# A change to a kernel

A Trainium2 kernel in Tile for eight cores. Each change is traced through the code before it is run; then its result is given, and at the end why.

## The inputs

From the reference program:

~~~python
kernel_name = 'mk_xattn_ffn_d1_seqx_r8_f20e63'
~~~

The reference program's inputs, by name, type and shape, before any split over the cores:

~~~text
x: bfloat16 [16, 128, 256]
fside_S2_0: bfloat16 [128]
ctx_2048: bfloat16 [16, 128, 256]
L0_xattn_k: bfloat16 [16, 256]
L0_ffn_w_gate: bfloat16 [256, 8]
L0_ffn_w1: bfloat16 [8, 256, 512]
L0_ffn_w3: bfloat16 [8, 256, 512]
L0_ffn_w2: bfloat16 [8, 512, 256]
~~~

## The kernel

This version passes the check below.

~~~python
import numpy as np
import ml_dtypes
from concourse import mybir
import concourse.bass as bass
from concourse.libnrt import PhysicalAddress, logical_to_physical_core_id
from concourse.kernels.custom_comms.operand import get_peer_info
F32 = mybir.dt.float32
BF = mybir.dt.bfloat16
ALU = mybir.AluOpType
AF = mybir.ActivationFunctionType
CORES = ("core_a", "core_b", "hbm")
EPS = 1e-5
C = 64
def input_shard_spec():
    return {
        "x": (None, CORES, None),
        "ctx_2048": (None, CORES, None),
        "fside_S2_0": (CORES,),
        "L0_xattn_k": (CORES, None),
    }
def phys_of(arm, q):
    lg = arm.logical - arm.logical % 8 + q
    return PhysicalAddress.from_phys(logical_to_physical_core_id(lg, arm.node_id_4), node_id=arm.node_id_4)
def const_table():
    t = np.zeros((128, 128 * 4 + 64 + 8), np.float32)
    p = np.arange(128)[:, None]
    m = np.arange(128)[None, :]
    t[:, 0:128] = p == m
    t[:, 128:256] = p + m == 127
    t[:, 256:384] = (p % 16) == (m % 16)
    t[:, 384:512] = p <= m
    t[:, 512:576] = np.arange(1, 65)[None, :]
    t[:, 576:584] = -2e-7 * np.arange(8)[None, :]
    return t.astype(ml_dtypes.bfloat16)
def kernel(tc, ins, outs):
    nc = tc.nc
    x, ctx, kk, bias = ins["x"], ins["ctx_2048"], ins["L0_xattn_k"], ins["fside_S2_0"]
    wg, w1, w3, w2 = ins["L0_ffn_w_gate"], ins["L0_ffn_w1"], ins["L0_ffn_w3"], ins["L0_ffn_w2"]
    out = outs[0]
    V = nc.vector
    ctab = nc.inline_tensor(const_table())
    zero = nc.inline_tensor(np.zeros((2, 128), ml_dtypes.bfloat16))
    with (
        tc.sbuf_pool(name="const", bufs=1) as cp,
        tc.sbuf_pool(name="work", bufs=2) as wp,
        tc.tile_pool(name="dr", bufs=1, space=bass.MemoryType.DRAM) as dp,
        tc.psum_pool(name="pbig", bufs=4) as pbig,
        tc.psum_pool(name="pt", bufs=2) as pt,
        tc.psum_pool(name="pacc", bufs=1) as pacc,
    ):
        pad = dp.tile([2, 384], BF, name="pad")
        ct = cp.tile([128, 584], BF, name="ct")
        sk = cp.tile([128, 2], BF, name="sk")
        wgs = cp.tile([128, 2, 8], BF, name="wgs")
        xs = [cp.tile([128, 256], BF, name="xs%d" % h) for h in range(2)]
        cs = [cp.tile([128, 256], BF, name="cs%d" % h) for h in range(2)]
        def rows(t, h):
            return t[:, h * 8:(h + 1) * 8, :].rearrange("b i l -> i b l")
        nc.scalar.dma_start(out=pad[:, 128:384], in_=kk[:, :])
        nc.sync.dma_start(out=xs[0][:], in_=rows(x, 0))
        nc.gpsimd.dma_start(out=pad[:, 0:128], in_=zero[:, :])
        nc.scalar.dma_start(out=cs[0][:], in_=rows(ctx, 0))
        nc.sync.dma_start(out=xs[1][:], in_=rows(x, 1))
        nc.sync.dma_start(out=ct[:, 0:256], in_=ctab[:, 0:256])
        nc.gpsimd.dma_start(out=cs[1][:], in_=rows(ctx, 1))
        nc.gpsimd.dma_start(out=ct[:, 256:584], in_=ctab[:, 256:584])
        nc.gpsimd.dma_start(out=wgs[:], in_=wg[:, :].rearrange("(k p) e -> p k e", p=128))
        for h in range(2):
            nc.gpsimd.dma_start(out=sk[:, h:h + 1], in_=bias[h * 8:h * 8 + 8].unsqueeze(1).unsqueeze(2).to_broadcast([8, 16, 1]))
        warm = cp.tile([128, 512], BF, name="warm")
        V.memset(warm[:].bitcast(mybir.dt.uint32), 0)
        epsb = cp.tile([128, 1], F32, name="epsb")
        V.memset(epsb[:], EPS)
        ones = cp.tile([128, 128], BF, name="ones")
        V.memset(ones[:], 1.0 / 256)
        rcv = [cp.tile([128, 8, 256], BF, name="rcv%d" % h) for h in range(2)]
        V.memset(rcv[0][:].bitcast(mybir.dt.uint32), 0)
        nc.gpsimd.memset(rcv[1][:].bitcast(mybir.dt.uint32), 0)
        with tc.collective(replica_groups=[list(range(8))], shared_outs=[rcv[0][:], rcv[1][:]], sems=2) as cc, tc.manual_schedule():
            body(tc, nc, cp, wp, dp, pbig, pt, pacc, rcv, cc, ctab, pad, ct, sk, wgs, xs, cs, warm, epsb, ones,
                 w1, w3, w2, out)
def body(tc, nc, cp, wp, dp, pbig, pt, pacc, rcv, cc, ctab, pad, ct, sk, wgs, xs, cs, warm, epsb, ones, w1, w3, w2, out):
    V, S, T, G, D = nc.vector, nc.scalar, nc.tensor, nc.gpsimd, nc.sync
    gt = [cp.tile([128, 256], BF, name="gt%d" % h) for h in range(2)]
    gn = [cp.tile([128, 256], BF, name="gn%d" % h) for h in range(2)]
    w1s = [cp.tile([128, 2, 2, 512], BF, name="w1s%d" % q) for q in range(4)]
    w3s = [cp.tile([128, 2, 2, 512], BF, name="w3s%d" % q) for q in range(4)]
    w2s = [cp.tile([128, 2, 4, 256], BF, name="w2s%d" % q) for q in range(4)]
    def load_w(q):
        D.dma_start(out=w1s[q][:], in_=w1[2 * q:2 * q + 2].rearrange("e (k p) i -> p e k i", p=128))
        D.dma_start(out=w3s[q][:], in_=w3[2 * q:2 * q + 2].rearrange("e (k p) i -> p e k i", p=128))
        D.dma_start(out=w2s[q][:], in_=w2[2 * q:2 * q + 2].rearrange("e (k p) i -> p e k i", p=128))
    for h in range(2):
        p0 = pad[:]
        D.dma_start(out=gt[h][:], in_=bass.AP(p0.tensor, p0.offset + h * 384 + 1, [[1, 128], [1, 256]]))
    for q in range(4):
        load_w(q)
    S.preload_act_table_set("natural_log_exp_and_others")
    ident = ct[:, 0:128]
    flipm = ct[:, 128:256]
    bmask = ct[:, 256:384]
    tri = ct[:, 384:512]
    iota1 = ct[:, 512:576]
    tie = ct[:, 576:584]
    skf = cp.tile([128, 2], F32, name="skf")
    mh = [cp.tile([128, 128], BF, name="mh%d" % h) for h in range(2)]
    acc = [pacc.tile([128, 512], F32, name="acc%d" % h) for h in range(2)]
    res = [cp.tile([128, 256], F32, name="res%d" % h) for h in range(2)]
    xn = [cp.tile([128, 256], BF, name="xn%d" % h) for h in range(2)]
    P = [[cp.tile([128, 2, C], BF, name="P%d%d" % (h, q)) for q in range(4)] for h in range(2)]
    PTs = [cp.tile([128, 4, 128], BF, name="PTs%d" % h) for h in range(2)]
    wgh = cp.tile([128, 2, 2, 8], BF, name="wgh")
    z = [dict(), dict()]
    def warmup(n):
        wt = pbig.tile([128, 512], F32, name="wt", tag="big")
        for i in range(n):
            T.matmul(wt[:], warm[:, 0:128], warm[:], start=True, stop=True)
    def ln_stats(h):
        st = wp.tile([128, 6], F32, name="st")
        mv = wp.tile([128, 2], F32, name="mv")
        rs = wp.tile([128, 1], F32, name="rs")
        V.bn_stats(st[:], xs[h][:])
        V.bn_aggr(mv[:], st[:])
        S.activation(rs[:], mv[:, 1:2], AF.Ln, bias=epsb[:])
        S.activation(rs[:], rs[:], AF.Exp, scale=-0.5)
        z[h].update(mv=mv, rs=rs)
    def ln_apply(h):
        v = cp.tile([128, 256], BF, name="v%d" % h)
        V.tensor_scalar(out=v[:], in0=xs[h][:], scalar1=z[h]["mv"][:, 0:1], scalar2=z[h]["rs"][:, 0:1], op0=ALU.subtract, op1=ALU.mult)
        z[h]["v"] = v
    def trans(h, src, name, evac):
        tp = pt.tile([128, 2, 128], BF, name="tp", tag="t")
        for s in range(2):
            T.transpose(tp[:, s, :], src[:, s * 128:(s + 1) * 128], ident)
        o = cp.tile([128, 2, 128], BF, name="%s%d" % (name, h))
        evac(o[:], tp[:])
        z[h][name] = o
    def toeplitz(h, evac):
        gp = pt.tile([128, 256], F32, name="gp", tag="t")
        T.matmul(gp[:], flipm, gt[h][:], start=True, stop=True)
        evac(gn[h][:], gp[:])
    def gate_prep():
        gm = pt.tile([128, 8], F32, name="gm", tag="t")
        for s in range(2):
            T.matmul(gm[:], ones[:], wgs[:, s, :], start=s == 0, stop=s == 1)
        wf = wp.tile([128, 2, 8], F32, name="wf")
        V.tensor_tensor(out=wf[:], in0=wgs[:], in1=gm[:].unsqueeze(1).to_broadcast([128, 2, 8]), op=ALU.subtract)
        V.tensor_scalar(out=wf[:], in0=wf[:], scalar1=1.0 / 30.0, scalar2=None, op0=ALU.mult)
        G.tensor_copy(wgh[:, 0], wf[:])
        G.tensor_tensor(out=wgh[:, 1], in0=wf[:], in1=wgh[:, 0], op=ALU.subtract)
    def kvm(h, s):
        kv = cp.tile([128, 8, 8, 16], BF, name="kv%d%d" % (h, s))
        V.tensor_tensor(
            out=kv[:],
            in0=z[h]["vT"][:, s, :].rearrange("p (i b) -> p i b", i=8).unsqueeze(2).to_broadcast([128, 8, 8, 16]),
            in1=z[h]["cT"][:, s, :].rearrange("p (j b) -> p j b", j=8).unsqueeze(1).to_broadcast([128, 8, 8, 16]),
            op=ALU.mult)
        z[h]["kv%d" % s] = kv
    def vxm(h):
        vx = wp.tile([128, 256], BF, name="vx")
        V.tensor_tensor(out=vx[:], in0=z[h]["v"][:], in1=cs[h][:], op=ALU.mult)
        z[h]["vx"] = vx
    def upm(h):
        up = pt.tile([128, 256], F32, name="up", tag="t")
        T.matmul(up[:], mh[h][:], z[h]["vx"][:], start=True, stop=True)
        z[h]["up"] = up
    def pum(h):
        pu = wp.tile([128, 256], BF, name="pu")
        V.tensor_tensor(out=pu[:], in0=z[h]["up"][:], in1=cs[h][:], op=ALU.mult)
        z[h]["pu"] = pu
    def resid(h):
        T.matmul(acc[h][:, 0:256], ident, xs[h][:], start=True, stop=False)
    def skipsum(h):
        T.matmul(acc[h][:, 0:256], ident, z[h]["pu"][:], start=False, stop=False)
    def conv(h, s, c):
        y = pbig.tile([128, 4, 8, 16], F32, name="y", tag="big")
        def sl(t):
            return z[h]["kv%d" % t][:, 4 * c:4 * c + 4].rearrange("p i j b -> p (i j b)")
        yo = y[:].rearrange("p i j b -> p (i j b)")
        if s == 0:
            T.matmul(yo, gn[h][:, 0:128], sl(0), start=True, stop=True)
        else:
            T.matmul(yo, gn[h][:, 128:256], sl(0), start=True, stop=False)
            T.matmul(yo, gn[h][:, 0:128], sl(1), start=False, stop=True)
        z[h]["y%d%d" % (s, c)] = y
    def ycopy(h, s, c):
        yb = wp.tile([128, 4, 8, 16], BF, name="yb", bufs=4)
        S.copy(yb[:], z[h]["y%d%d" % (s, c)][:])
        z[h]["y%d%d" % (s, c)] = yb
    def prod(h, s, c):
        src = z[h]["y%d%d" % (s, c)]
        pr = wp.tile([128, 4, 8, 16], BF, name="pr", bufs=4)
        V.tensor_tensor(
            out=pr[:], in0=src[:],
            in1=z[h]["cT"][:, s, c * 64:(c + 1) * 64].rearrange("p (i b) -> p i b", i=4).unsqueeze(2).to_broadcast([128, 4, 8, 16]),
            op=ALU.mult)
        z[h]["pr%d%d" % (s, c)] = pr
    def isum(h, s, c, last=False):
        pr = z[h]["pr%d%d" % (s, c)]
        for i in range(4):
            T.matmul(acc[h][:, s * 128:(s + 1) * 128], pr[:, i].rearrange("p j b -> p (j b)"), ident, start=False, stop=last and i == 3)
    def r_stats(h):
        sb = wp.tile([128, 256], BF, name="sb")
        S.copy(sb[:], acc[h][:, 0:256])
        st = wp.tile([128, 6], F32, name="st2")
        mv = wp.tile([128, 2], F32, name="mv2")
        V.bn_stats(st[:], acc[h][:, 0:256])
        V.bn_aggr(mv[:], st[:])
        z[h].update(sb=sb, mv2=mv)
    def r_trans(h):
        trans(h, z[h]["sb"], "sT", S.copy)
    def r_logits(h):
        lg = pt.tile([128, 8], F32, name="lg", tag="t")
        for s in range(2):
            for u in range(2):
                T.matmul(lg[:], z[h]["sT"][:, s, :], wgh[:, u, s, :], start=s == 0 and u == 0, stop=s == 1 and u == 1)
        z[h]["lg"] = lg
    def r_top(h):
        mv, lg = z[h]["mv2"], z[h]["lg"]
        I32 = mybir.dt.int32
        ve, nv, y0, a1, y1, a2, y2 = [wp.tile([128, 1], F32, name="nw%d" % i) for i in range(7)]
        nr, m8, t = [wp.tile([128, 8], F32, name="rt%d" % i) for i in range(3)]
        mask = wp.tile([128, 8], BF, name="mask")
        key = wp.tile([128, 8], BF, name="key")
        cum = pt.tile([128, 8], F32, name="cum", tag="t")
        V.tensor_scalar(out=ve[:], in0=mv[:, 1:2], scalar1=EPS, scalar2=None, op0=ALU.add)
        V.tensor_scalar(out=nv[:], in0=mv[:, 1:2], scalar1=EPS, scalar2=-0.5, op0=ALU.add, op1=ALU.mult)
        V.tensor_scalar(out=y0[:].bitcast(I32), in0=ve[:].bitcast(I32), scalar1=-0.5, scalar2=float(0x5F3759DF), op0=ALU.mult, op1=ALU.add)
        V.scalar_tensor_tensor(out=a1[:], in0=y0[:], scalar=nv[:, 0:1], in1=y0[:], op0=ALU.mult, op1=ALU.mult)
        V.scalar_tensor_tensor(out=nr[:], in0=lg[:], scalar=y0[:, 0:1], in1=tie, op0=ALU.mult, op1=ALU.add)
        V.scalar_tensor_tensor(out=y1[:], in0=a1[:], scalar=1.5008909, in1=y0[:], op0=ALU.add, op1=ALU.mult)
        V.max(m8[:], nr[:])
        V.scalar_tensor_tensor(out=a2[:], in0=y1[:], scalar=nv[:, 0:1], in1=y1[:], op0=ALU.mult, op1=ALU.mult)
        V.tensor_scalar(out=mask[:], in0=nr[:], scalar1=m8[:, 1:2], scalar2=None, op0=ALU.is_ge)
        T.matmul(cum[:], tri, mask[:], start=True, stop=True)
        V.scalar_tensor_tensor(out=y2[:], in0=a2[:], scalar=1.5000006, in1=y1[:], op0=ALU.add, op1=ALU.mult)
        S.activation(t[:], lg[:], AF.Tanh, scale=y2[:, 0:1])
        V.tensor_scalar(out=xn[h][:], in0=acc[h][:, 0:256], scalar1=mv[:, 0:1], scalar2=y2[:, 0:1], op0=ALU.subtract, op1=ALU.mult)
        V.tensor_tensor(out=key[:], in0=cum[:], in1=mask[:], op=ALU.mult)
        z[h].update(t=t, key=key)
    def r_P(h, q):
        V.tensor_tensor(
            out=P[h][q][:],
            in0=iota1.unsqueeze(1).to_broadcast([128, 2, C]),
            in1=z[h]["key"][:, 2 * q:2 * q + 2].unsqueeze(2).to_broadcast([128, 2, C]),
            op=ALU.is_equal)
    def r_w(h):
        t = z[h]["t"]
        tm, d, th, den, ed = [wp.tile([128, 8], F32, name="rw%d" % i) for i in range(5)]
        ssum = wp.tile([128, 1], F32, name="ssum")
        w = wp.tile([128, 8], BF, name="w")
        V.max(tm[:], t[:])
        G.tensor_scalar(out=d[:], in0=t[:], scalar1=tm[:, 0:1], scalar2=None, op0=ALU.subtract)
        S.activation(th[:], d[:], AF.Tanh, scale=15.0)
        G.tensor_scalar(out=den[:], in0=th[:], scalar1=-1.0, scalar2=1.0, op0=ALU.mult, op1=ALU.add)
        V.reciprocal(den[:], den[:])
        V.scalar_tensor_tensor(out=ed[:], in0=th[:], scalar=1.0, in1=den[:], op0=ALU.add, op1=ALU.mult, accum_out=ssum[:])
        V.reciprocal(ssum[:], ssum[:])
        G.tensor_scalar(out=w[:], in0=ed[:], scalar1=ssum[:, 0:1], scalar2=None, op0=ALU.mult)
        PW = [wp.tile([128, 2, C], BF, name="PW%d" % q) for q in range(4)]
        for q in range(4):
            G.tensor_tensor(out=PW[q][:], in0=P[h][q][:], in1=w[:, 2 * q:2 * q + 2].unsqueeze(2).to_broadcast([128, 2, C]), op=ALU.mult)
        z[h]["PW"] = PW
    def r_PT(h):
        ptp = pt.tile([128, 4, 128], BF, name="ptp", tag="t")
        for q in range(4):
            T.transpose(ptp[:, q, :], z[h]["PW"][q][:].rearrange("p e c -> p (e c)"), ident)
        S.copy(PTs[h][:], ptp[:])
    U = [(0, 0), (1, 0), (2, 0), (0, 1), (1, 1), (3, 0), (2, 1), (3, 1)]
    f = {}
    def gather(k):
        if k >= len(U):
            return
        q, h = U[k]
        xgp = pt.tile([128, 2, 128], F32, name="xgp", tag="t")
        for s in range(2):
            T.matmul(xgp[:, s, :], xn[h][:, s * 128:(s + 1) * 128], P[h][q][:].rearrange("p e c -> p (e c)"), start=True, stop=True)
        xg = wp.tile([128, 2, 128], BF, name="xg", bufs=3)
        S.copy(xg[:], xgp[:])
        f[k, "xg"] = xg
    def hid(k):
        if k >= len(U):
            return
        q, h = U[k]
        xg = f[k, "xg"]
        h1 = pbig.tile([128, 2, 4, C], F32, name="h1", tag="big")
        h3 = pbig.tile([128, 2, 4, C], F32, name="h3", tag="big")
        for hp, ws in ((h1, w1s[q]), (h3, w3s[q])):
            for e in range(2):
                for ib in range(4):
                    for s in range(2):
                        T.matmul(hp[:, e, ib, :], ws[:, e, s, ib * 128:(ib + 1) * 128], xg[:, s, e * C:(e + 1) * C], start=s == 0, stop=s == 1)
        sg = wp.tile([128, 2, 4, C], BF, name="sg")
        S.activation(sg[:], h1[:], AF.Silu)
        f[k, "h3"], f[k, "sg"] = h3, sg
    def gate(k):
        if (k, "hh") in f:
            return
        h3, sg = f[k, "h3"], f[k, "sg"]
        hh = wp.tile([128, 2, 4, C], BF, name="hh")
        V.tensor_tensor(out=hh[:], in0=h3[:], in1=sg[:], op=ALU.mult)
        f[k, "hh"] = hh
    def down(k):
        q, h = U[k]
        gate(k)
        hh = f[k, "hh"]
        yp = pt.tile([128, 256], F32, name="yp", tag="t")
        for ib in range(4):
            for e in range(2):
                T.matmul(yp[e * C:(e + 1) * C, :], hh[:, e, ib, :], w2s[q][:, e, ib, :], start=ib == 0, stop=ib == 3)
        ys = wp.tile([128, 256], BF, name="ys")
        V.tensor_copy(ys[:], yp[:])
        f[k, "ys"] = ys
    def scatter(k):
        if k < 0:
            return
        q, h = U[k]
        n = [u[1] for u in U[:k]].count(h)
        T.matmul(acc[h][:, 256:512], PTs[h][:, q, :], f[k, "ys"][:], start=n == 0, stop=n == 3)
        if n == 3:
            V.tensor_tensor(out=rcv[h][:, 0, :], in0=acc[h][:, 256:512], in1=res[h][:], op=ALU.add)
            send(h)
    def send(h):
        for arm in tc.SwitchCoreId(engines=[mybir.EngineType.Pool]):
            r = arm.logical % 8
            if r != 0:
                info = get_peer_info(arm.pa, phys_of(arm, 0))
                cc.remote_dma(rcv[h][:, r, :], rcv[h][:, 0, :], remote_sem=cc.sems[h], pid=info.peer_pid,
                              routing_id=info.peer_routing_id, dma_engine_mask=info.peer_dma_mask)
            else:
                cc.wait_entry_barrier(synchronizes=[])
                tot = sum(bin(get_peer_info(phys_of(arm, q), arm.pa).peer_dma_mask).count("1") for q in range(1, 8))
                cc.wait_inc(cc.sems[h], tot, acquire=[rcv[h][:]])
        D.dma_start(
            out=out[:, :, :].rearrange("b (c h j) l -> h j b c l", c=8, h=2, j=8)[h],
            in_=rcv[h][:])
    warmup(7)
    ln_stats(0)
    ln_stats(1)
    ln_apply(0)
    S.preload_act_table_set("silu_and_others")
    trans(0, cs[0], "cT", V.tensor_copy)
    trans(0, z[0]["v"], "vT", V.tensor_copy)
    kvm(0, 0)
    ln_apply(1)
    trans(1, cs[1], "cT", S.copy)
    trans(1, z[1]["v"], "vT", S.copy)
    warmup(3)
    kvm(0, 1)
    toeplitz(0, S.copy)
    toeplitz(1, S.copy)
    G.tensor_copy(skf[:], sk[:])
    for h in range(2):
        G.tensor_scalar(out=mh[h][:], in0=bmask, scalar1=skf[:, h:h + 1], scalar2=None, op0=ALU.mult)
    vxm(0)
    conv(0, 0, 0)
    conv(0, 0, 1)
    conv(0, 1, 0)
    conv(0, 1, 1)
    upm(0)
    kvm(1, 0)
    vxm(1)
    prod(0, 0, 0)
    ycopy(0, 0, 1)
    ycopy(0, 1, 0)
    ycopy(0, 1, 1)
    gate_prep()
    resid(0)
    resid(1)
    prod(0, 0, 1)
    isum(0, 0, 0)
    pum(0)
    isum(0, 0, 1)
    prod(0, 1, 0)
    skipsum(0)
    isum(0, 1, 0)
    prod(0, 1, 1)
    conv(1, 0, 0)
    isum(0, 1, 1, True)
    kvm(1, 1)
    conv(1, 0, 1)
    r_stats(0)
    r_trans(0)
    ycopy(1, 0, 0)
    conv(1, 1, 0)
    r_logits(0)
    conv(1, 1, 1)
    r_top(0)
    r_P(0, 0)
    upm(1)
    gather(0)
    ycopy(1, 0, 1)
    prod(1, 0, 0)
    prod(1, 0, 1)
    r_P(0, 1)
    ycopy(1, 1, 0)
    ycopy(1, 1, 1)
    hid(0)
    isum(1, 0, 0)
    isum(1, 0, 1)
    pum(1)
    prod(1, 1, 0)
    prod(1, 1, 1)
    gather(1)
    skipsum(1)
    isum(1, 1, 0)
    isum(1, 1, 1, True)
    r_P(0, 2)
    r_P(0, 3)
    gate(0)
    r_stats(1)
    hid(1)
    r_trans(1)
    r_w(0)
    down(0)
    r_PT(0)
    r_logits(1)
    r_top(1)
    gather(2)
    S.copy(res[0][:], acc[0][:, 0:256])
    S.copy(res[1][:], acc[1][:, 0:256])
    for q in range(2):
        r_P(1, q)
    hid(2)
    down(1)
    scatter(0)
    gather(3)
    for q in range(2, 4):
        r_P(1, q)
    r_w(1)
    hid(3)
    gather(4)
    down(2)
    scatter(1)
    r_PT(1)
    for k in range(3, 8):
        hid(k + 1)
        gather(k + 2)
        down(k)
        scatter(k - 1)
    scatter(7)
~~~

## The check

Each version is built for the chip and then run in the instruction-level simulator with its race detector on. The run must end, and the outputs must be finite and agree with the reference within bounds. A version can fail by a data race, a semaphore race, a deadlock, NaN or inf, wrong values, a read of memory that it has not written, or a refusal by the build. The simulator fills memory that was never written with NaN and refuses most reads of bytes that still belong to an earlier tile. Tile gives a tile its slot at its first write; tiles of one tag take their slots in the order in which the code first writes them, while other ready work may be reordered; a deadlock over slots is found when the kernel is built.

## Change 1, to the kernel above

~~~diff
--- before.py
+++ after.py
@@ -59,12 +59,12 @@
         nc.scalar.dma_start(out=pad[:, 128:384], in_=kk[:, :])
         nc.sync.dma_start(out=xs[0][:], in_=rows(x, 0))
         nc.gpsimd.dma_start(out=pad[:, 0:128], in_=zero[:, :])
-        nc.scalar.dma_start(out=cs[0][:], in_=rows(ctx, 0))
         nc.sync.dma_start(out=xs[1][:], in_=rows(x, 1))
-        nc.sync.dma_start(out=ct[:, 0:256], in_=ctab[:, 0:256])
-        nc.gpsimd.dma_start(out=cs[1][:], in_=rows(ctx, 1))
+        nc.gpsimd.dma_start(out=ct[:, 0:256], in_=ctab[:, 0:256])
+        nc.sync.dma_start(out=cs[0][:], in_=rows(ctx, 0))
+        nc.sync.dma_start(out=cs[1][:], in_=rows(ctx, 1))
+        nc.gpsimd.dma_start(out=wgs[:], in_=wg[:, :].rearrange("(k p) e -> p k e", p=128))
         nc.gpsimd.dma_start(out=ct[:, 256:584], in_=ctab[:, 256:584])
-        nc.gpsimd.dma_start(out=wgs[:], in_=wg[:, :].rearrange("(k p) e -> p k e", p=128))
         for h in range(2):
             nc.gpsimd.dma_start(out=sk[:, h:h + 1], in_=bias[h * 8:h * 8 + 8].unsqueeze(1).unsqueeze(2).to_broadcast([8, 16, 1]))
         warm = cp.tile([128, 512], BF, name="warm")
@@ -340,100 +340,104 @@
     ln_apply(0)
     S.preload_act_table_set("silu_and_others")
     trans(0, cs[0], "cT", V.tensor_copy)
+    warmup(1)
     trans(0, z[0]["v"], "vT", V.tensor_copy)
+    ln_apply(1)
     kvm(0, 0)
-    ln_apply(1)
     trans(1, cs[1], "cT", S.copy)
-    trans(1, z[1]["v"], "vT", S.copy)
-    warmup(3)
-    kvm(0, 1)
     toeplitz(0, S.copy)
     toeplitz(1, S.copy)
+    kvm(0, 1)
+    trans(1, z[1]["v"], "vT", S.copy)
     G.tensor_copy(skf[:], sk[:])
     for h in range(2):
         G.tensor_scalar(out=mh[h][:], in0=bmask, scalar1=skf[:, h:h + 1], scalar2=None, op0=ALU.mult)
-    vxm(0)
     conv(0, 0, 0)
     conv(0, 0, 1)
     conv(0, 1, 0)
     conv(0, 1, 1)
-    upm(0)
-    kvm(1, 0)
-    vxm(1)
+    gate_prep()
     prod(0, 0, 0)
     ycopy(0, 0, 1)
     ycopy(0, 1, 0)
+    vxm(0)
+    upm(0)
     ycopy(0, 1, 1)
-    gate_prep()
     resid(0)
     resid(1)
     prod(0, 0, 1)
     isum(0, 0, 0)
+    prod(0, 1, 0)
+    isum(0, 0, 1)
     pum(0)
-    isum(0, 0, 1)
-    prod(0, 1, 0)
-    skipsum(0)
     isum(0, 1, 0)
     prod(0, 1, 1)
+    skipsum(0)
+    isum(0, 1, 1, True)
+    kvm(1, 0)
+    r_stats(0)
+    kvm(1, 1)
+    r_trans(0)
     conv(1, 0, 0)
-    isum(0, 1, 1, True)
-    kvm(1, 1)
     conv(1, 0, 1)
-    r_stats(0)
-    r_trans(0)
+    r_logits(0)
     ycopy(1, 0, 0)
+    ycopy(1, 0, 1)
     conv(1, 1, 0)
-    r_logits(0)
     conv(1, 1, 1)
     r_top(0)
     r_P(0, 0)
-    upm(1)
+    ycopy(1, 1, 0)
     gather(0)
-    ycopy(1, 0, 1)
+    ycopy(1, 1, 1)
     prod(1, 0, 0)
     prod(1, 0, 1)
+    vxm(1)
+    upm(1)
+    isum(1, 0, 0)
+    prod(1, 1, 0)
+    hid(0)
+    isum(1, 0, 1)
+    prod(1, 1, 1)
+    pum(1)
     r_P(0, 1)
-    ycopy(1, 1, 0)
-    ycopy(1, 1, 1)
-    hid(0)
-    isum(1, 0, 0)
-    isum(1, 0, 1)
-    pum(1)
-    prod(1, 1, 0)
-    prod(1, 1, 1)
+    isum(1, 1, 0)
+    skipsum(1)
+    isum(1, 1, 1, True)
     gather(1)
-    skipsum(1)
-    isum(1, 1, 0)
-    isum(1, 1, 1, True)
     r_P(0, 2)
-    r_P(0, 3)
     gate(0)
     r_stats(1)
+    r_trans(1)
     hid(1)
-    r_trans(1)
     r_w(0)
+    r_logits(1)
+    r_P(0, 3)
     down(0)
+    gather(2)
+    r_top(1)
+    hid(2)
     r_PT(0)
-    r_logits(1)
-    r_top(1)
-    gather(2)
-    S.copy(res[0][:], acc[0][:, 0:256])
-    S.copy(res[1][:], acc[1][:, 0:256])
-    for q in range(2):
-        r_P(1, q)
-    hid(2)
+    r_P(1, 0)
+    gather(3)
     down(1)
     scatter(0)
-    gather(3)
-    for q in range(2, 4):
-        r_P(1, q)
-    r_w(1)
+    r_P(1, 1)
+    S.copy(res[0][:], acc[0][:, 0:256])
     hid(3)
+    r_P(1, 2)
+    r_P(1, 3)
+    S.copy(res[1][:], acc[1][:, 0:256])
     gather(4)
     down(2)
+    r_w(1)
     scatter(1)
+    hid(4)
+    gather(5)
+    down(3)
+    scatter(2)
     r_PT(1)
-    for k in range(3, 8):
+    for k in range(4, 8):
         hid(k + 1)
         gather(k + 2)
         down(k)
~~~

### Trace

1. The diff, hunk by hunk.
 - Loads: `cs[0]` moves from the scalar queue to sync, `cs[1]` from gpsimd to sync, and `ct[:, 0:256]` from sync to gpsimd. `wgs` now comes before `ct[:, 256:584]`.
 - Front part: `warmup(3)` becomes `warmup(1)` (pool `pbig`, tag "big"). `ln_apply(1)`, `toeplitz`, `kvm(0,1)`, `vxm`, `upm` and `gate_prep` move (pool `pt`, tag "t", 2 slots).
 - Half 0 sum and half 1 convolution: `isum`, `skipsum`, `pum`, `kvm(1,*)`, `conv(1,*)` and `ycopy(1,*)` are reordered (tags "big", "yb", "pr", and `acc`).
 - Routing: `r_P(0,1)`, `r_P(0,3)`, `r_trans(1)`, `r_logits(1)`, `r_top(1)`, `gather(2)` and `r_P(1,*)` move.
 - Tail: the `res` copies and `r_w(1)` move. The k=3 trip is written out and the loop starts at 4.

2. Loads. Is any consumer left without its writer? All the same regions are still written: `ct` 0:256 and 256:584, both `cs`, `wgs`, and `sk`. Tile generates the semaphores from tile accesses, and no cast, transpose or accumulate is added, so each queue may carry its copy. The order of issue on a queue is not needed.

3. Tag "big", 4 slots. First writes run wt(7), wt(1), y00, y01, y10, y11 for half 0. y10 and y11 reuse the two warm-up slots, which have no reader. `conv(1,0,0)` needs y00, read by `prod(0,0,0)`, and `conv(1,0,1)` needs y01, read by `ycopy(0,0,1)`; both come earlier. `conv(1,1,0)` and `conv(1,1,1)` need the two slots freed by `ycopy(0,1,0)` and `ycopy(0,1,1)`. `hid(0)` takes the slots of half 1's y00 and y01, copied before it; `hid(1)` takes y10 and y11. `hid(2)` takes the h1/h3 of `hid(0)`, whose readers are Silu and `gate(0)`, earlier. `hid(3)` follows `down(1)`, which calls `gate(1)`. All of these close.

4. Tags "yb" and "pr", 4 slots each. "yb" number 5 is `ycopy(1,0,1)`, over number 1, whose reader `prod(0,0,1)` is done. Numbers 6 and 7 follow `prod(0,1,0)` and `prod(0,1,1)`. "pr" number 5 is `prod(1,0,0)`, over pr000, read by `isum(0,0,0)`. Each reader stands earlier in the code.

5. Accumulation in `acc[0][:, 0:256]`: does any matmul come before the `start=True` of `resid(0)`? No: `resid(0)` and `resid(1)` precede every `isum` and `skipsum`. `skipsum(0)` follows `pum(0)`, and `r_stats(0)` follows the last `isum`. The same holds for half 1. The `res` copies now follow `scatter(0)`, whose `start=True` hits columns 256:512 of the same bank. The Trainium skill's PSUM page says that `first_mm` clears written-bits over the bank and leaves the data, so columns 0:256 still read correctly. No later matmul adds into 0:256.

6. Tag "t", 2 slots, first part. `upm(0)` to `pum(0)` has no other first write between. `upm(1)` to `pum(1)` has none either, since `hid(0)` is in "big". `lg` and `cum` of half 0 fill the two slots, and `gather(0)` comes after `r_top(0)`. These close.

7. Tag "t", routing of half 1. The first writes run: xgp of `gather(1)`, tp of `r_trans(1)`, lg of `r_logits(1)`, yp of `down(0)`, xgp of `gather(2)`. lg takes xgp's slot and yp takes tp's, so the xgp of `gather(2)` needs lg's slot. lg is still to be read, in `r_top(1)`, by `in0=lg[:]` for `nr` and by `S.activation(t[:], lg[:], AF.Tanh, scale=y2[:, 0:1])`. Both stand after `gather(2)`.

8. Is that a cycle? Kept in code order on ScalarE, `S.copy(xg[:], xgp[:])` of `gather(2)` precedes the Tanh. The copy waits for the matmul, the matmul for lg's release, and the release for the Tanh: a cycle. If ready work may pass, `nr`, y1, y2 and the Tanh depend on neither cum nor xgp. They run first, lg is released, and the order xgp then cum can be kept. The block is under `tc.manual_schedule()`, whose exact freedom is not printed. This is a possible deadlock, not one certain on every schedule.

9. Moved `r_P` calls. Who writes each `P[h][q]` before its first read?
 - `gather(0)` reads `P[0][0]`, written after `r_top(0)`. `gather(1)` reads `P[0][1]`, written by the moved `r_P(0,1)` just before. `gather(2)` reads `P[0][2]`, also written.
 - `r_w(0)` loops `for q in range(4): G.tensor_tensor(out=PW[q][:], in0=P[h][q][:], ...)`. Trips q=0, 1 and 2 find written tiles. Trip q=3 reads `P[0][3]`.
 - The new order is `hid(1)`, `r_w(0)`, `r_logits(1)`, `r_P(0, 3)`. The removed `r_P(0, 3)` stood before `gate(0)`; the new one stands after `r_w(0)`.
 
10. Could another line fill `P[0][3]`? The list P makes one separate tile per h and q in the bufs=1 pool, and only `r_P` writes `P[h][q]`. No memset covers it. Dependencies follow code order, so the later `r_P(0, 3)` is a write after that read, not its source. Reordering of ready work cannot make it the producer. The Pool read of 128 x 128 bf16 elements therefore finds bytes that nothing has written, and the tile has not had the first write that gives it a slot. In the simulator such bytes are NaN.

11. Half 1 and the tail. `r_P(1,0)` precedes `gather(3)`, `r_P(1,1)` precedes `gather(4)`, and all four precede `r_w(1)`. `r_PT(0)` precedes `scatter(0)`. `r_PT(1)` precedes `scatter(3)`, the first with h=1, in trip k=4. The trip k=3 is written out as `hid(4)`, `gather(5)`, `down(3)`, `scatter(2)`, and trips 4 to 7 then do `hid(5)` onward. Both `res` copies precede the sends. These close.

12. Weighing. The read of `P[0][3]` in `r_w(0)` before its only writer is fixed by the code order and holds on every schedule. The slot cycle of step 8 would appear at the build, but only if the order on ScalarE is rigid. The forecast is a read of memory that was never written, with the slot deadlock as the rival.

Verdict before the run: it reads memory that it has not written, or goes out of bounds (chance of passing: 3 in 100).

### Result

The version read memory that it had not written, or went out of bounds.

~~~text
concourse.bass_interp.WorkerFailure: Worker process crashed during simulation: 1 (exit code 1), 2 (exit code 1), 3 (exit code 1), 4 (exit code 1), 5 (exit code 1), 6 (exit code 1), 7 (exit code 1), 8 (exit code 1)
Worker 1 raised RuntimeError: Attempt to read data for sbuf tensor P03_190 (id: 44) accessed memory that's uninitialized
(The other workers' errors are in this exception's `raised`, and on stderr.)
~~~

## Trying a fix

Steps 9 and 10 found this fault. The message's sbuf tensor P03_190 (id: 44) is `P[0][3]`, named "P03", which trip q=3 of `r_w(0)` reads before the moved `r_P(0, 3)` writes it. The write has to stand ahead of `r_w(0)`.

~~~diff
--- before.py
+++ after.py
@@ -411,7 +411,7 @@
     r_trans(1)
     hid(1)
+    r_P(0, 3)
     r_w(0)
     r_logits(1)
-    r_P(0, 3)
     down(0)
     gather(2)
~~~

With `r_P(0, 3)` ahead of `r_w(0)`, all four `P[0][q]` are written before the loop reads them, and `key` is long ready. The patch adds no PSUM tile, and the run reached simulation, so the tag "t" order of step 7 built without deadlock. The remaining risk is later code never simulated, chiefly the `res` copies after `scatter(0)` has cleared the bank's written-bits. That risk is small, since the data stays. Chance of passing: 88 in 100.

The patched version passed the check.

The run confirms that the first write of `P[0][3]` now precedes its read in `r_w(0)`, and that the `res` copies after `scatter(0)` give right values in the simulator; the patched version was not run on a chip. The patch cures the fault. It gives up only the late place of `r_P(0, 3)` behind `r_w(0)` and `r_logits(1)`. By the code, any place after `r_top(0)` and before `r_w(0)` would serve.

## Why change 1 failed

Tile derives dependencies from the order in which accesses are traced, so a write that the code places after a read can only wait for that read, never feed it. Before the change, `r_P(0, 3)` stood before `gate(0)`, ahead of `r_w(0)`.

By the code's order a chip would be harmed too: Pool would multiply `w` by whatever SBUF held, and the scatter for q=3, h=0 would add wrong rows.

The trace in hindsight. Steps 9 and 10 decided it.

Step 7 errs in "so the xgp of `gather(2)` needs lg's slot": slots of a tag come from a free pool, and yp's slot is free once `V.tensor_copy(ys[:], yp[:])` has read it, so xgp can take that one while lg stays live. Step 8 builds its cycle on this, and the "possible deadlock" did not occur. The failing version was built and reached simulation, and the patched version keeps `gather(2)` before `r_top(1)` and passes. Step 8 also left open the unprinted freedom under `tc.manual_schedule()`; the result shows that there is no deadlock, but not how much freedom there is.

Step 7's list of "t" first writes stands in the patched version unchanged.

To carry over. When a reorder moves a call that fills one tile of a list, find every read of that tile, loops over the whole list included, here `for q in range(4)` in `r_w`, and check that each element's writer still stands before it.
